# A change to a kernel

A Trainium2 kernel in raw Bass. Each change is traced through the code before it is run; then its result is given, and at the end why.

## The inputs

The reference program's inputs, by name, type and shape:

~~~text
x: float32 [1250, 512]
src: int32 [20000]
dst: int32 [20000]
L0_gnn_W: float32 [512, 512]
L0_gnn_a: float32 [1024, 1]
L0_gnn_base_w: float32 [512, 512]
L0_gnn_spline_w: float32 [512, 512, 8]
L1_gnn_W: float32 [3, 512, 512]
L1_gnn_b: float32 [3, 512]
L1_gnn_gamma: float32 [3, 512]
L1_gnn_beta: float32 [3, 512]
~~~

## The kernel

This version passes the check below. Parts that the changes do not touch are left out, as marked.

~~~python
from contextlib import ExitStack
import concourse.bass as bass
from concourse import mybir
F32 = mybir.dt.float32
F32R = mybir.dt.float32r
F16 = mybir.dt.float16
I32 = mybir.dt.int32
ALU = mybir.AluOpType
ACT = mybir.ActivationFunctionType
AX = mybir.AxisListType.X
P = 128
N = 1250
D = 512
E = 20000
LAYERS = 3
NT = -(-N // P)
NP = NT * P
DC = D // P
NG = 3
G = 418
NGP = NG * G
TAIL = N - (NT - 1) * P
LASTG = N - (NG - 1) * G
HALF = NP // 2
HB = HALF // 2
SUB = P // 2
STEPS = NP // SUB
WIN = 10
CHUNKS = 160
WINDOWS = CHUNKS // WIN
EP = CHUNKS * P
NO_NODE = 4096
ROWS = 125
ROWLEN = E // ROWS
SPL = 8
KB = SPL + 1
BLK = DC * D
INV_STEP = 2.5
LEAK = 0.2
EPS = 1e-5
PAIR = 2
UNITS = KB * DC // PAIR
SUNITS = SPL * DC // PAIR
RING = 6
EARLY = 2
AHEAD = 4
YB = 4
def build(nc, x, xT, src_c, dst_c, dst_flat, W, a, wk, gwT, gvec, outT):
    x1_dram = nc.dram_tensor("x1_scratch", (D, N), F32, kind="Internal").ap()
    with ExitStack() as ctx:
        def sem(name):
            return ctx.enter_context(nc.semaphore(name))
        base = 16512
        used = {}
        def at(name, col, shape, dt):
            size = 1
            for s in shape:
                size *= s
            size = size * (2 if dt == F16 else 4)
            used[name] = (col, col + -(-size // 4))
            return nc.alloc_sbuf_tensor_at(name, [P, *shape], dt, offset=base + 4 * col)
        Z1, Z2, Z3, Z4, Z5 = 0, 12800, 31232, 36352, 50432
        CT = at("CT", Z1, [NT, NP], F16)
# ... lines 64 to 66 left out
        XT = at("XT", Z1, [DC, NGP], F32)
        CF = at("CF", Z1, [NT, NP], F32R)
        WKf = at("WKf", Z2, [KB, BLK], F32)
        WKh = at("WKh", Z2, [KB, 2, BLK], F16)
        XH = at("XH", Z2, [DC, NP], F32R)
        XL = at("XL", Z2 + 5120, [DC, NP], F32R)
        GWf = at("GWf", Z2 + 10240, [DC, D], F32)
        GWH = at("GWH", Z2 + 12288, [DC, D], F32R)
        GWL = at("GWL", Z2 + 14336, [DC, D], F32R)
        C9 = at("C9", Z2 + 16384, [NP], F16)
        XR = at("XR", Z2, [DC, NGP], F32)
        hx = at("hx", Z3, [NT, D], F32)
        EX = at("EX", Z3, [3, NP], F32)
        EX1 = at("EX1", Z3 + 3 * NP, [NP], F32)
        AGG = at("AGG", Z3, [DC, NGP], F32)
        Z = at("Z", Z3, [DC, NGP], F32)
        hH = at("hH", Z4, [NT, D], F16)
        hL = at("hL", Z4 + 2560, [NT, D], F16)
        OS = at("OS", Z4 + 5120, [2, WIN, HALF], F16)
        AL = at("AL", Z4 + 5120, [NT, NP], F16)
        U = at("U", Z4 + 5120, [NP], F32)
        SCR = at("SCR", Z4 + 6400, [NP], F32)
        MSK = at("MSK", Z4 + 7680, [2, NP], F16)
        DG = at("DG", Z4 + 8960, [2, NT, P], F32)
        DG2 = at("DG2", Z4 + 11520, [NT, P], F32)
        OD = at("OD", Z4 + 11520, [2, P, WIN], F16)
        WAB = at("WAB", Z4 + 12800, [2, D], F32)
        PQ = at("PQ", Z4 + 11520, [2, NP], F32)
        WS = at("WS", Z4 + 11520, [2, BLK // 2], F32)
        UC = PAIR * G
        kv, ka, kb, kc01, kd = (at(f"k{n}", Z4 + i * 2 * UC, [2, UC], F32) for i, n in enumerate("vabcd"))
        kc2 = at("kc2", Z1 + DC * NGP, [UC], F32)
        kc = [kc01[:, 0, :], kc01[:, 1, :], kc2[:, :]]
        BHL = at("BHL", Z4 + 10 * UC, [RING, 2, PAIR, G], F16)
# ... lines 101 to 106 left out
        YH = at("YH", Z4, [NT, D], F32R)
        YL = at("YL", Z4 + 5120, [NT, D], F32R)
        z5 = [Z5]
        def small(name, shape, dt=F32):
            h = at(name, z5[0], shape, dt)
            z5[0] = -(-used[name][1] // 8) * 8
            return h
# ... lines 114 to 126 left out
        cen = small("cen", [SPL])
        tiny = small("tiny", [2])
        mv = small("mv", [3, NT])
# ... lines 130 to 134 left out
        wsc = small("wsc", [4])
# ... lines 136 to 141 left out
        dvb = small("dvb", [NP])
# ... lines 143 to 153 left out
        JC = at("JC", Z4 + 5120, [STEPS, CHUNKS], F32)
        JW = at("JW", Z4 + 2560, [2 * DC, D], F16)
        JH = at("JH", Z4 + 5120, [2 * NT, D], F16)
        dsti2 = at("dsti2", Z4, [CHUNKS], I32)
        rowd = at("rowd", Z4 + 160, [ROWLEN], F32)
        DVD = at("DVD", dvb_at, [NT, P], F32)
        tot = at("tot", Z4 + 320, [4, STEPS + 2], F32)
        RDN = at("RDN", Z4 + 13568, [G], F32)
        bank = ctx.enter_context(nc.psum_tensor("bank", [P, 8, 512], F32))
        LNQ = [lnq[:, :], lnq1[:, :]]
        WSR = [WS[:, 0, :], WS[:, 1, :], WS3[:, :]]
# ... lines 165 to 194 left out
        dvb_set = sem("dvb_set")
# ... lines 196 to 199 left out
        dv_spread = sem("dv_spread")
# ... lines 201 to 224 left out
        agg_out = sem("agg_out")
# ... lines 226 to 233 left out
        k_abs = sem("k_abs")
        k_clip = sem("k_clip")
        k_sq = sem("k_sq")
        k_cubea = sem("k_cubea")
        k_cubeb = sem("k_cubeb")
        k_val = sem("k_val")
        k_silu = sem("k_silu")
        k_high = sem("k_high")
        k_low = sem("k_low")
        k_used = sem("k_used")
        kan_copied = sem("kan_copied")
# ... lines 245 to 260 left out
        y_low = sem("y_low")
        z_done = sem("z_done")
        z_out = sem("z_out")
# ... lines 264 to 268 left out
        def each(ap, n):
            return bass.AP(ap.tensor, ap.offset, [ap.ap[0], [0, n], ap.ap[1]])
        def wide(ap, m):
            return bass.AP(ap.tensor, ap.offset, [ap.ap[0], ap.ap[1], [0, m]])
        block = ctx.enter_context(nc.Block())
        @block.sync
        def _(sp):
# ... lines 276 to 283 left out
            sp.dma_start(hx[:, 0:NT - 1, :], x[0:(NT - 1) * P, :].rearrange("(t p) d -> p t d", p=P)).then_inc(x_in, 16)
            sp.dma_start(hx[0:TAIL, NT - 1, :], x[(NT - 1) * P:N, :]).then_inc(x_in, 16)
            for i in range(KB):
                if i >= 1:
                    sp.wait_ge(wk_in, 16 * i)
                sp.dma_start(WKf[:, i, :].rearrange("p (c o) -> p c o", c=DC),
                             wk[i * D:(i + 1) * D, :].rearrange("(c p) o -> p c o", p=P)).then_inc(wk_in, 16)
            sp.dma_start(gpar[:, :, :, :], gvec).then_inc(gpar_in, 16)
            sp.wait_ge(agg_unit, (DC + 1) * NG)
            sp.dma_start(XT[:, :, 0:N], xT.rearrange("(c p) n -> p c n", p=P)).then_inc(xT_in, 16)
            for l in range(LAYERS):
                if l > 0:
                    sp.wait_ge(gw_low, l)
                else:
                    sp.wait_ge(k_used, (NG - 1) * UNITS + RING + PAIR * 6)
                sp.dma_start(GWf[:, :, :], gwT[l].rearrange("(c p) o -> p c o", p=P)).then_inc(gw_in, 16)
                if l == 0:
                    sp.wait_ge(kan_copied, NG + 1)
                    sp.dma_start(x1_dram.rearrange("(c p) n -> p c n", p=P), XT[:, :, 0:N]).then_inc(x1_out, 16)
            sp.wait_ge(y_done, LAYERS * NT)
            sp.wait_ge(x1_out, 16)
            sp.dma_start(XR[:, :, 0:N], x1_dram.rearrange("(c p) n -> p c n", p=P)).then_inc(xr_in, 16)
            for c in range(DC):
                sp.wait_ge(out_set, c + 1)
                sp.dma_start(outT[c * P:(c + 1) * P, :], Z[:, c, 0:N]).then_inc(stored, 16)
            sp.wait_ge(stored, 16 * DC)
        @block.gpsimd
        def _(pool):
# ... lines 312 to 323 left out
            for j in range(NT):
                pool.wait_ge(att_high, j + 1)
                nc.gpsimd.tensor_tensor(AL[:, j, :], EX[:, j % 3, :], CT[:, j, :], ALU.subtract).then_inc(att_low, 1)
            for n in range(2 * KB):
                pool.wait_ge(wk_scaled, 2 * (n // 2) + 2)
                pool.wait_ge(wk_high, n + 1)
                part = slice(n % 2 * (BLK // 2), (n % 2 + 1) * (BLK // 2))
                nc.gpsimd.tensor_tensor(WKh[:, n // 2, 1, part], WSR[n % 3], WKh[:, n // 2, 0, part], ALU.subtract
                                        ).then_inc(wk_low, 1)
            pool.wait_ge(dvc_set, 1)
            pool.wait_ge(wk_low, 2 * KB)
            nc.gpsimd.tensor_tensor(DVD[:, :, :], each(ident[:, :], NT), wide(dvc[:, :], P), ALU.mult
                                    ).then_inc(dv_diag, 1)
            pool.wait_ge(agg_unit, (DC + 1) * NG)
            nc.gpsimd.memset(XT[:, :, N:NGP], 0.0).then_inc(xpad_set, 1)
            with pool.Fori(0, NG) as g:
                for u in range(SUNITS):
                    pool.wait_ge(k_sq, g * SUNITS + (u + 1))
                    nc.gpsimd.tensor_tensor(kd[:, u % 2, :], kd[:, u % 2, :], kb[:, u % 2, :], ALU.mult
                                            ).then_inc(k_cubeb, 1)
            def split_weights(l):
                pool.wait_ge(gw_high, l + 1)
                nc.gpsimd.tensor_tensor(GWL[:, :, :], GWf[:, :, :], GWH[:, :, :].bitcast(F32), ALU.subtract
                                        ).then_inc(gw_low, 1)
            pool.wait_ge(k_used, (NG - 1) * UNITS + RING + PAIR * 8)
            split_weights(0)
            pool.wait_ge(k_used, NG * UNITS + RING)
            nc.gpsimd.memset(XH[:, :, NGP:NP].bitcast(F32), 0.0).then_inc(xpads_zero, 1)
            nc.gpsimd.memset(XL[:, :, NGP:NP].bitcast(F32), 0.0).then_inc(xpads_zero, 1)
            for t in range(NT):
                pool.wait_ge(cf_copied, t + 1)
                d = CF[:, t, t * P:(t + 1) * P]
                nc.gpsimd.tensor_tensor(d, d.bitcast(F32), ident[:, :], ALU.add).then_inc(cf_set, 1)
            for l in range(1, LAYERS):
                pool.wait_ge(y_done, NT * l)
                split_weights(l)
        @block.scalar
        def _(act):
            act.wait_ge(wa_spread, 1)
            nc.scalar.copy(WAB[:, :, :], bank[:, 4:6, :]).then_inc(wa_set, 1)
            def copy_sub(t, half, n):
                act.wait_ge(sub_counted, n + 2)
                for s in range(2):
                    src = bank[s * SUB:(s + 1) * SUB, 2 * half:2 * half + 2, 0:HB]
                    dst = CT[half * SUB:(half + 1) * SUB, t:t + 1, s * HALF:(s + 1) * HALF]
                    ins = nc.scalar.copy(dst.rearrange("p a (b c) -> p (a b) c", b=2), src)
                ins.then_inc(sub_copied, 1)
            def statistics(t):
                act.wait_ge(x_in, 32)
                act.wait_ge(wa_set, 1)
                for i in range(2):
                    nc.scalar.activation(bank[:, 4 + i, :], hx[:, t + i, :], ACT.Identity, accum_out=mv[:, 0, t + i:t + i + 1])
                act.drain()
                nc.scalar.mul(mv[:, 1, t:t + 2], mv[:, 0, t:t + 2], -1.0 / D)
                act.drain()
                for i in range(2):
                    nc.scalar.activation(bank[:, 4 + i, :], hx[:, t + i, :], ACT.Square, bias=mv[:, 1, t + i:t + i + 1],
                                         accum_out=mv[:, 2, t + i:t + i + 1])
                act.drain()
            def activations(t):
                act.wait_ge(ln_rows, 1)
                for i in (t, t + 1):
                    nc.scalar.activation(hx[:, i, :], hx[:, i, :], ACT.Relu, bias=lnr[:, 1, i:i + 1],
                                         scale=lnr[:, 0, i:i + 1]).then_inc(h_rows, 1)
                for i in (t, t + 1):
                    act.wait_ge(h_rows, i + 1)
                    nc.scalar.copy(hH[:, i, :], hx[:, i, :]).then_inc(h_high, 1)
# ... lines 391 to 428 left out
            def exponentials(j):
                if j >= 3:
                    act.wait_ge(att_low, j - 2)
                if j >= 2:
                    act.wait_ge(att_f32, j - 1)
                nc.scalar.activation(EX[:, j % 3, :], PQ[:, 0, :], ACT.Exp, bias=mx[:, 4, j:j + 1])
                nc.scalar.activation(EX2[j % 2], PQ[:, 1, :], ACT.Exp, bias=mx[:, 5, j:j + 1]).then_inc(exps, 1)
            exponentials(0)
            for j in range(NT):
                if j + 1 < NT:
                    exponentials(j + 1)
                act.wait_ge(att_f32, j + 1)
                nc.scalar.copy(CT[:, j, :], EX[:, j % 3, :]).then_inc(att_high, 1)
            act.wait_ge(wscale_set, 1)
            act.wait_ge(att_f32, NT)
            for i in range(KB):
                for n in (2 * i, 2 * i + 1):
                    if n >= 3:
                        act.wait_ge(wk_low, n - 2)
                    part = slice(n % 2 * (BLK // 2), (n % 2 + 1) * (BLK // 2))
                    nc.scalar.mul(WSR[n % 3], WKf[:, i, part], wsc[:, 0:1]).then_inc(wk_scaled, 1)
                for n in (2 * i, 2 * i + 1):
                    act.wait_ge(wk_scaled, n + 1)
                    part = slice(n % 2 * (BLK // 2), (n % 2 + 1) * (BLK // 2))
                    nc.scalar.copy(WKh[:, i, 0, part], WSR[n % 3]).then_inc(wk_high, 1)
            nc.scalar.activation(mv[:, 1, 0:1], tiny[:, 0:1], ACT.Abs)
            act.wait_ge(agg_out, NG * DC)
            with act.Fori(0, NG) as g:
                def distance(u):
                    act.wait_ge(agg_out, NG * DC)
                    src = AGG[:, PAIR * (u % 2):PAIR * (u % 2) + PAIR, bass.ds(g * G, G)]
                    nc.scalar.activation(kv[:, u % 2, :].rearrange("p (c n) -> p c n", c=PAIR), src, ACT.Abs,
                                         bias=cen[:, u // 2:u // 2 + 1], scale=INV_STEP).then_inc(k_abs, 1)
                def high(u):
                    act.wait_ge(k_used, g * UNITS + (u + 1))
                    nc.scalar.copy(BHL[:, u % RING, 0, :, :], kc[u % 3].rearrange("p (c n) -> p c n", c=PAIR)
                                   ).then_inc(k_high, 1)
                distance(0)
                for u in range(SUNITS):
                    if u + 1 < SUNITS:
                        distance(u + 1)
                    if u >= 2:
                        act.wait_ge(k_val, g * SUNITS + (u - 1))
                        high(u - 2)
                    act.wait_ge(k_clip, g * SUNITS + (u + 1))
                    act.wait_ge(k_low, g * UNITS + (u + 1))
                    nc.scalar.activation(kc[u % 3], ka[:, u % 2, :], ACT.Square, scale=(1.0 / 6.0) ** 0.5)
                    nc.scalar.activation(kd[:, u % 2, :], kb[:, u % 2, :], ACT.Square, scale=(4.0 / 6.0) ** 0.5
                                         ).then_inc(k_sq, 1)
                for u in range(SUNITS, UNITS):
                    act.wait_ge(k_low, g * UNITS + (u + 1))
                    act.wait_ge(k_val, g * SUNITS + (u - 1))
                    high(u - 2)
                    src = AGG[:, PAIR * (u % 2):PAIR * (u % 2) + PAIR, bass.ds(g * G, G)]
                    nc.scalar.activation(kc[u % 3].rearrange("p (c n) -> p c n", c=PAIR), src, ACT.Silu
                                         ).then_inc(k_silu, 1)
                for u in range(SUNITS, UNITS):
                    act.wait_ge(k_silu, g * (UNITS - SUNITS) + (u - SUNITS + 1))
                    high(u)
            def deviation(g):
                act.wait_ge(ln_var, g + 1)
                if g >= 2:
                    act.wait_ge(ln_y, g - 1)
                nc.scalar.activation(rst[:, g % 2, :], bank[:, 6 + g % 2, 0:G], ACT.Sqrt, bias=tiny[:, 1:2],
                                     scale=1.0 / D).then_inc(ln_std, 1)
            def high_part(g):
                act.wait_ge(ln_y, g + 1)
                nc.scalar.activation(XH[:, :, g * G:(g + 1) * G], AGG[:, :, g * G:(g + 1) * G], ACT.Relu
                                     ).then_inc(x_high, 1)
            def squared(g):
                act.wait_ge(ln_dev, g + 1)
                if g >= 2:
                    act.wait_ge(ln_sqadded, g - 1)
                nc.scalar.activation(sq2[:, 1 - g % 2, :, :], AGG[:, :, g * G:(g + 1) * G], ACT.Square).then_inc(ln_sqr, 1)
            nc.scalar.activation(wsc[:, 3:4], tiny[:, 0:1], ACT.Sqrt)
            act.wait_ge(dv_spread, 1)
            nc.scalar.copy(dvb[:, :], bank[:, 5:8, :].rearrange("p b c -> p (b c)")[:, 0:NP]).then_inc(dvb_set, 1)
# ... lines 506 to 508 left out
            act.wait_ge(k_used, (NG - 1) * UNITS + RING + PAIR * 7)
            nc.scalar.copy(GWH[:, :, :], GWf[:, :, :]).then_inc(gw_high, 1)
            deviation(0)
            deviation(1)
            act.wait_ge(k_used, NG * UNITS + RING)
            high_part(0)
            nc.scalar.copy(C9[:, :], C16[:, NT - 1, :]).then_inc(c9_set, 1)
            high_part(1)
            squared(2)
            deviation(2)
            def widen(t):
                act.wait_ge(c9_set, 1)
                act.wait_ge(x1_out, 16)
                act.wait_ge(ln_dev, NG)
                if t >= NT // 2:
                    act.wait_ge(cf_copied, t)
                src = C9[:, :] if t == NT - 1 else C16[:, t, :]
                nc.scalar.copy(CF[:, t, :], src).then_inc(cf_copied, 1)
            def feature_high(l, t):
                act.wait_ge(y_done, l * NT + (t + 1))
                nc.scalar.mul(YH[:, t, :], bank[:, t % YB, :], dvc[:, t:t + 1]).then_inc(y_high, 1)
# ... lines 530 to 556 left out
        def _(dve):
            V = nc.vector
            def diagonals(out, cols, done):
                n = out.shape[1]
                V.tensor_tensor(out, each(ident[:, :], n), wide(cols, P), ALU.mult).then_inc(done, 1)
            V.memset(ones[:, :], 1.0)
            V.memset(ones16[:, :], 1.0)
            V.memset(zero16[:, :], 0.0)
            V.memset(cnt[:, :], 0.0)
            for p in range(SPL):
                V.memset(cen[:, p:p + 1], 0.5 * SPL - 0.5 - p)
            V.memset(tiny[:, 0:1], 1e-30)
            V.memset(tiny[:, 1:2], EPS)
            dve.drain()
            V.memset(wsc[:, :], 0.0).then_inc(consts2_set, 1)
            for i, (free, n) in enumerate(((sub_counted, 2), (g_onehots_used, 2), (sub_copied, 2), (k_used, RING),
                                           (k_low, 3), (kan_copied, 1), (y_low, YB), (z_out, YB))):
# ... lines 574 to 627 left out
            def extract(first, step, buf, done):
                V.tensor_scalar(kwin[:, buf, :], key[:, bass.ds(first, WIN)], koff[:, bass.ds(step, 1)], None,
                                ALU.subtract)
                V.tensor_copy(swin[:, buf, :], srcm[:, bass.ds(first, WIN)]).then_inc(done, 1)
            def destination_rows(buf):
                V.tensor_tensor(OD[:, buf, :, :], iotaw[:, :, :], each(kwin[:, buf, :], P), ALU.is_equal)
            def source_rows(buf, k0, k1, ready):
                for k in range(k0, k1):
                    ins = V.tensor_scalar(OS[:, buf, k, :], iota[:, :], swin[:, buf, k:k + 1], None, ALU.is_equal)
                ins.then_inc(ready, 1)
            def row_scales():
                dve.wait_ge(ln_rowstd, 1)
                V.reciprocal(lnr[:, 0, :], lnr[:, 0, :])
                dve.drain()
                V.tensor_tensor(lnr[:, 1, :], mv[:, 1, :], lnr[:, 0, :], ALU.mult).then_inc(ln_rows, 1)
            bad = dve.value_load(ctl[0:1, STEPS:STEPS + 1], min_val=0, max_val=1 << 20)
            with dve.If(bad > 0):
                def every_window(d):
                    with dve.Fori(0, WINDOWS // 2) as w:
                        for buf in range(2):
                            n = (d * (WINDOWS // 2) + w) * 2 + buf
                            dve.wait_ge(g_onehots_used, n + 1)
                            extract(w * (2 * WIN) + buf * WIN, d, buf, g_window_set)
                            dve.wait_ge(g_window_set, n + 1)
                            destination_rows(buf)
                            source_rows(buf, 0, WIN // 2, g_onehots)
                            source_rows(buf, WIN // 2, WIN, g_onehots)
# ... lines 655 to 662 left out
                def one_window(t):
                    for half in range(2):
                        dve.wait_ge(sub_counted, t * 2 + (half + 1))
                        dve.wait_ge(window_set, t * 2 + (half + 1))
                        destination_rows(half)
                        source_rows(half, 0, WIN // 2, onehots)
                        first = dve.value_load(ctl[0:1, bass.ds(t * 2 + (half + 1), 1)], min_val=0, max_val=CHUNKS - WIN)
                        dve.drain()
                        extract(first, t * 2 + (half + 1), 1 - half, window_set)
                        source_rows(half, WIN // 2, WIN, onehots)
# ... lines 673 to 731 left out
            for g in range(NG):
# ... lines 733 to 739 left out
                for c in range(DC):
                    dve.wait_ge(agg_unit, u + 2 + c)
                    V.tensor_tensor(AGG[:, c, g * G:(g + 1) * G], bank[:, (u + 1 + c) % 8, 0:G], RDN[:, :], ALU.mult
                                    ).then_inc(agg_out, 1)
            dve.wait_ge(agg_unit, (DC + 1) * NG)
            def low(g, u):
                dve.wait_ge(k_high, g * UNITS + (u + 1))
                V.tensor_tensor(BHL[:, u % RING, 1, :, :].rearrange("p c n -> p (c n)"), kc[u % 3],
                                BHL[:, u % RING, 0, :, :].rearrange("p c n -> p (c n)"), ALU.subtract).then_inc(k_low, 1)
            def turn(g, u):
                v = (u - 1) % 2
                if u < SUNITS:
                    dve.wait_ge(k_abs, g * SUNITS + (u + 1))
                    V.tensor_scalar(ka[:, u % 2, :], kv[:, u % 2, :], 2.0, 2.0, ALU.min, ALU.subtract)
                    V.tensor_scalar(kb[:, u % 2, :], kv[:, u % 2, :], 1.0, 1.0, ALU.min, ALU.subtract
                                    ).then_inc(k_clip, 1)
                if u >= 1:
                    dve.wait_ge(k_sq, g * SUNITS + u)
                    V.tensor_tensor(kc[(u - 1) % 3], kc[(u - 1) % 3], ka[:, v, :], ALU.mult).then_inc(k_cubea, 1)
                if u >= 2:
                    low(g, u - 2)
                if u >= 1:
                    dve.wait_ge(k_cubea, g * SUNITS + u)
                    dve.wait_ge(k_cubeb, g * SUNITS + u)
                    V.tensor_tensor(kc[(u - 1) % 3], kd[:, v, :], kc[(u - 1) % 3], ALU.subtract).then_inc(k_val, 1)
            def copied(g):
                dve.wait_ge(k_used, g * UNITS + (UNITS + RING))
                dve.wait_ge(xT_in, 16)
                dve.wait_ge(xpad_set, 1)
                for c in range(DC):
                    xc = XT[:, c, bass.ds(g * G, G)]
                    ins = V.scalar_tensor_tensor(xc, bank[:, c, 0:G], wsc[:, 1:2], xc, ALU.mult, ALU.add)
                ins.then_inc(kan_copied, 1)
            def group(g, last):
                for u in range(AHEAD, SUNITS + 1):
                    turn(g, u)
                for u in range(SUNITS - 1, UNITS):
                    low(g, u)
                if not last:
                    for u in range(AHEAD):
                        turn(g + 1, u)
                if not last:
                    copied(g)
            for u in range(AHEAD):
                turn(0, u)
            with dve.Fori(0, NG - 1) as g:
                group(g, False)
            group(NG - 1, True)
            def chunk_sum(out, src, done):
                V.tensor_tensor(out, src[:, 0, :], src[:, 1, :], ALU.add)
                V.tensor_tensor(lnp[:, :], src[:, 2, :], src[:, 3, :], ALU.add)
                dve.drain()
                V.tensor_tensor(out, out, lnp[:, :], ALU.add).then_inc(done, 1)
                dve.drain()
            def added(g):
                if g >= 2:
                    dve.wait_ge(ln_sum, g - 1)
                chunk_sum(lnx[:, g % 2, :], XT[:, :, g * G:(g + 1) * G], ln_added)
            def centered(g):
                dve.wait_ge(ln_sum, g + 1)
                for c in range(DC):
                    ins = V.scalar_tensor_tensor(AGG[:, c, g * G:(g + 1) * G], bank[:, 4 + g % 2, 0:G], -1.0 / D,
                                                 XT[:, c, g * G:(g + 1) * G], ALU.mult, ALU.add)
                ins.then_inc(ln_dev, 1)
            def squares_added(g):
                dve.wait_ge(ln_sqr, g + 1)
                if g >= 2:
                    dve.wait_ge(ln_var, g - 1)
                chunk_sum(LNQ[g % 2], sq2[:, 1 - g % 2, :, :], ln_sqadded)
            def inverse(g):
                dve.wait_ge(ln_std, g + 1)
                V.reciprocal(rst[:, g % 2, :], rst[:, g % 2, :]).then_inc(ln_inv, 1)
            def normalized(g):
                dve.wait_ge(ln_inv, g + 1)
                for c in range(DC):
                    y = AGG[:, c, g * G:(g + 1) * G]
                    ins = V.tensor_tensor(y, y, rst[:, g % 2, :], ALU.mult)
                ins.then_inc(ln_y, 1)
            def split_low(g):
                dve.wait_ge(x_high, g + 1)
                y = slice(g * G, (g + 1) * G)
                V.scalar_tensor_tensor(XL[:, :, y], AGG[:, :, y], 0.0, XH[:, :, y].bitcast(F32), ALU.max, ALU.subtract
                                       ).then_inc(x_low, 1)
            def feature_low(l, t):
                dve.wait_ge(y_high, l * NT + (t + 1))
                V.scalar_tensor_tensor(YL[:, t, :], bank[:, t % YB, :], dvc[:, t:t + 1], YH[:, t, :].bitcast(F32),
                                       ALU.mult, ALU.subtract).then_inc(y_low, 1)
# ... lines 827 to 850 left out
            def finish(l, c, last):
                if last:
                    dve.wait_ge(xr_in, 16)
                    dve.wait_ge(relu_set, l * DC + (c + 1))
                    V.tensor_tensor(Z[:, c, 0:N], Z[:, c, 0:N], XR[:, c, 0:N], ALU.add).then_inc(out_set, 1)
                else:
                    dve.wait_ge(x_high, l * DC + (NG + c + 1))
                    V.tensor_tensor(XL[:, c, 0:NGP], Z[:, c, :], XH[:, c, 0:NGP].bitcast(F32), ALU.subtract
                                    ).then_inc(x_low, 1)
# ... lines 860 to 890 left out
        def _(pe):
# ... lines 892 to 895 left out
            def spread(b0, dg, n, done=None):
                for i in range(n):
                    ins = mm(bank[:, b0 + i // 4, (i % 4) * P:(i % 4 + 1) * P], ones[:, :], dg[:, i, :],
                             start=True, stop=True)
                if done is not None:
                    ins.then_inc(done, 1)
# ... lines 902 to 904 left out
            def count(half, buf, n, ready, used, start, stop):
                for k in range(WIN):
                    if k % (WIN // 2) == 0:
                        pe.wait_ge(ready, n * 2 + (k // (WIN // 2) + 1))
                    for b in range(2):
                        ins = mm(bank[:, 2 * half + b, 0:HB], OD[:, buf, :, k], OS[:, buf, k, b * HB:(b + 1) * HB],
                                 start=(start and k == 0), stop=(stop and k == WIN - 1))
                return ins.then_inc(used, 1)
# ... lines 913 to 960 left out
            def attend(g, k, j):
                cols = slice(g * G, (g + 1) * G)
                if k == 0:
                    parts = [(ones16[:, :], CT), (ones16[:, :], AL)]
                else:
                    fh, fl = (h[:, j, (k - 1) * P:k * P] for h in (hH, hL))
                    parts = [(fh, CT), (fh, AL), (fl, CT)]
                for i, (lhs, m) in enumerate(parts):
                    ins = mm(bank[:, ((DC + 1) * g + k) % 8, 0:G], lhs, m[:, j, cols],
                             start=(j == 0 and i == 0), stop=(j == NT - 1 and i == len(parts) - 1))
                if j == NT - 1:
                    ins.then_inc(agg_unit, 1)
# ... lines 973 to 990 left out
            def means(g):
                pe.wait_ge(ln_added, g + 1)
                if g >= 2:
                    pe.wait_ge(ln_dev, g - 1)
                mm(bank[:, 4 + g % 2, 0:G], ones[:, :], lnx[:, g % 2, :], start=True, stop=True).then_inc(ln_sum, 1)
            def variances(g):
                pe.wait_ge(ln_sqadded, g + 1)
                if g >= 2:
                    pe.wait_ge(ln_std, g - 1)
                mm(bank[:, 6 + g % 2, 0:G], ones[:, :], LNQ[g % 2], start=True, stop=True).then_inc(ln_var, 1)
            def units(g, last):
                for u in range(UNITS):
                    pe.wait_ge(k_low, g * UNITS + (u + 4))
                    if u == 0:
                        pe.wait_ge(kan_copied, g + 1)
                    for o in range(DC):
                        for q in range(PAIR):
                            wcol = (PAIR * (u % 2) + q) * D + o * P
                            wh, wl = (WKh[:, u // 2, i, wcol:wcol + P] for i in range(2))
                            bh, bl = (BHL[:, u % RING, i, q, :] for i in range(2))
                            for i, (lhs, rhs) in enumerate(((wh, bh), (wh, bl), (wl, bh))):
                                ins = mm(bank[:, o, 0:G], lhs, rhs, start=(u == 0 and q == 0 and i == 0),
                                         stop=(u == UNITS - 1 and q == PAIR - 1 and i == 2))
                    ins.then_inc(k_used, 1)
                    if last and u == UNITS - 5:
                        pe.wait_ge(dvb_set, 1)
                        means(0)
                        means(1)
                    if last and u == UNITS - 3:
                        variances(0)
                        variances(1)
            with pe.Fori(0, NG - 1) as g:
                units(g, False)
            units(NG - 1, True)
            means(2)
            pe.wait_ge(xpads_zero, 2)
            pe.wait_ge(kan_copied, NG + 1)
            def feature(t, c):
                xh, xl = (X[:, c, t * P:(t + 1) * P] for X in (XH, XL))
                for i, (lhs, rhs) in enumerate(((xh, GWH), (xh, GWL), (xl, GWH))):
                    ins = mm(bank[:, t % YB, :], lhs, rhs[:, c, :], start=(c == 0 and i == 0),
                             stop=(c == DC - 1 and i == 2))
                if c == DC - 1:
                    ins.then_inc(y_done, 1)
            def layer(l, first):
                pe.wait_ge(gw_low, l + 1)
# ... lines 1037 to 1066 left out
_ORDER = ["x", "xT", "src_c", "dst_c", "dst_flat", "W", "a", "wk", "gwT", "gvec"]
def kernel(**inputs):
# ... lines 1069 to 1072 left out
    src = np.pad(i["src"], (0, EP - E))
# ... lines 1074 to 1089 left out
    aps = [nc.dram_tensor(f"in_{k}", arrays[k].shape, mybir.dt.from_np(arrays[k].dtype), kind="ExternalInput").ap()
           for k in _ORDER]
    out = nc.dram_tensor("outT", (D, N), F32, kind="ExternalOutput").ap()
# ... lines 1093 to 1096 left out
~~~

## The check

Each version is built for the chip and then run in the instruction-level simulator with its race detector on. The run must end, and the outputs must be finite and agree with the reference within bounds. A version can fail by a data race, a semaphore race, a deadlock, NaN or inf, wrong values, a read of memory that it has not written, or a refusal by the build. The simulator fills memory that was never written with NaN and refuses most reads of bytes that still belong to an earlier tile.

## Change 1, to the kernel above

~~~diff
--- before.py
+++ after.py
@@ -40,10 +40,11 @@
 EPS = 1e-5
 PAIR = 2
 UNITS = KB * DC // PAIR
-SUNITS = SPL * DC // PAIR
+HALVES = DC // PAIR
+TWINS = SPL // 2
+TURNS = TWINS * HALVES
 RING = 6
 EARLY = 2
-AHEAD = 4
 YB = 4
 def build(nc, x, xT, src_c, dst_c, dst_flat, W, a, wk, gwT, gvec, outT):
     x1_dram = nc.dram_tensor("x1_scratch", (D, N), F32, kind="Internal").ap()
@@ -72,8 +73,8 @@
         XL = at("XL", Z2 + 5120, [DC, NP], F32R)
         GWf = at("GWf", Z2 + 10240, [DC, D], F32)
         GWH = at("GWH", Z2 + 12288, [DC, D], F32R)
-        GWL = at("GWL", Z2 + 14336, [DC, D], F32R)
-        C9 = at("C9", Z2 + 16384, [NP], F16)
+        GWL = at("GWL", Z2 + 16384, [DC, D], F32R)
+        C9 = at("C9", Z2 + 14336, [NP], F16)
         XR = at("XR", Z2, [DC, NGP], F32)
         hx = at("hx", Z3, [NT, D], F32)
         EX = at("EX", Z3, [3, NP], F32)
@@ -94,10 +95,11 @@
         PQ = at("PQ", Z4 + 11520, [2, NP], F32)
         WS = at("WS", Z4 + 11520, [2, BLK // 2], F32)
         UC = PAIR * G
-        kv, ka, kb, kc01, kd = (at(f"k{n}", Z4 + i * 2 * UC, [2, UC], F32) for i, n in enumerate("vabcd"))
-        kc2 = at("kc2", Z1 + DC * NGP, [UC], F32)
-        kc = [kc01[:, 0, :], kc01[:, 1, :], kc2[:, :]]
-        BHL = at("BHL", Z4 + 10 * UC, [RING, 2, PAIR, G], F16)
+        kx = at("kx", Z4, [9, UC], F32)
+        kr, ka, ks, kb = kx[:, 0:3, :], kx[:, 3:5, :], kx[:, 5:7, :], kx[:, 7:9, :]
+        kh = [at("kh0", Z4 + 7528, [2, UC], F16)[:, :, :], at("kh1", Z1 + DC * NGP, [2, UC], F16)[:, :, :]]
+        km = at("km", Z1 + DC * NGP + 840, [UC], F16)
+        BHL = at("BHL", Z4 + 8368, [RING, 2, PAIR, G], F16)
         sq2 = at("sq2", Z4, [2, DC, G], F32)
         lnx = at("lnx", Z4 + 2 * DC * G, [2, G], F32)
         lnp = at("lnp", Z4 + 2 * DC * G + 840, [G], F32)
@@ -231,13 +233,15 @@
         wk_scaled = sem("wk_scaled")
         wk_high = sem("wk_high")
         wk_low = sem("wk_low")
-        k_abs = sem("k_abs")
+        k_far = sem("k_far")
+        k_near = sem("k_near")
         k_clip = sem("k_clip")
         k_sq = sem("k_sq")
-        k_cubea = sem("k_cubea")
-        k_cubeb = sem("k_cubeb")
+        k_cube = sem("k_cube")
+        k_mask = sem("k_mask")
+        k_upper = sem("k_upper")
+        k_lower = sem("k_lower")
         k_val = sem("k_val")
-        k_silu = sem("k_silu")
         k_high = sem("k_high")
         k_low = sem("k_low")
         k_used = sem("k_used")
@@ -295,7 +299,7 @@
                 if l > 0:
                     sp.wait_ge(gw_low, l)
                 else:
-                    sp.wait_ge(k_used, (NG - 1) * UNITS + RING + PAIR * 6)
+                    sp.wait_ge(k_used, (NG - 1) * UNITS + RING + HALVES + 2 * 2 * HALVES)
                 sp.dma_start(GWf[:, :, :], gwT[l].rearrange("(c p) o -> p c o", p=P)).then_inc(gw_in, 16)
                 if l == 0:
                     sp.wait_ge(kan_copied, NG + 1)
@@ -336,16 +340,10 @@
                                     ).then_inc(dv_diag, 1)
             pool.wait_ge(agg_unit, (DC + 1) * NG)
             nc.gpsimd.memset(XT[:, :, N:NGP], 0.0).then_inc(xpad_set, 1)
-            with pool.Fori(0, NG) as g:
-                for u in range(SUNITS):
-                    pool.wait_ge(k_sq, g * SUNITS + (u + 1))
-                    nc.gpsimd.tensor_tensor(kd[:, u % 2, :], kd[:, u % 2, :], kb[:, u % 2, :], ALU.mult
-                                            ).then_inc(k_cubeb, 1)
             def split_weights(l):
                 pool.wait_ge(gw_high, l + 1)
                 nc.gpsimd.tensor_tensor(GWL[:, :, :], GWf[:, :, :], GWH[:, :, :].bitcast(F32), ALU.subtract
                                         ).then_inc(gw_low, 1)
-            pool.wait_ge(k_used, (NG - 1) * UNITS + RING + PAIR * 8)
             split_weights(0)
             pool.wait_ge(k_used, NG * UNITS + RING)
             nc.gpsimd.memset(XH[:, :, NGP:NP].bitcast(F32), 0.0).then_inc(xpads_zero, 1)
@@ -451,40 +449,77 @@
                     act.wait_ge(wk_scaled, n + 1)
                     part = slice(n % 2 * (BLK // 2), (n % 2 + 1) * (BLK // 2))
                     nc.scalar.copy(WKh[:, i, 0, part], WSR[n % 3]).then_inc(wk_high, 1)
-            nc.scalar.activation(mv[:, 1, 0:1], tiny[:, 0:1], ACT.Abs)
+            nc.scalar.activation(mv[:, 1, 0:1], tiny[:, 0:1], ACT.Silu)
+            act.wait_ge(dv_spread, 1)
+            nc.scalar.copy(dvb[:, :], bank[:, 5:8, :].rearrange("p b c -> p (b c)")[:, 0:NP]).then_inc(dvb_set, 1)
+            def agg_half(g, h):
+                return AGG[:, PAIR * h:PAIR * h + PAIR, g * G:(g + 1) * G]
+            def as_half(ap):
+                return ap.rearrange("p (c n) -> p c n", c=PAIR)
+            def middle(n):
+                g, j, h = n // TURNS, n % TURNS // HALVES, n % HALVES
+                if n >= 3:
+                    act.wait_ge(k_cube, n - 2)
+                nc.scalar.activation(as_half(kr[:, n % 3, :]), agg_half(g, h), ACT.Abs, bias=cen[:, j:j + 1],
+                                     scale=INV_STEP).then_inc(k_far, 1)
+            def nearest(n):
+                act.wait_ge(k_far, n + 1)
+                nc.scalar.activation(kr[:, n % 3, :], kr[:, n % 3, :], ACT.Abs, bias=cen[:, 4:5]).then_inc(k_near, 1)
+            def clipped(n):
+                act.wait_ge(k_near, n + 1)
+                if n >= 2:
+                    act.wait_ge(k_cube, n - 1)
+                nc.scalar.activation(ka[:, n % 2, :], kr[:, n % 3, :], ACT.Relu, bias=cen[:, 5:6], scale=-1.0)
+                nc.scalar.activation(kr[:, n % 3, :], kr[:, n % 3, :], ACT.Relu, bias=cen[:, 6:7], scale=-1.0
+                                     ).then_inc(k_clip, 1)
+            def squares_of(n, i):
+                act.wait_ge(k_clip, n + 1)
+                if i >= 2:
+                    act.wait_ge(k_low, i - 1)
+                nc.scalar.activation(ks[:, i % 2, :], ka[:, n % 2, :], ACT.Square, scale=(1.0 / 6.0) ** 0.5)
+                if n >= 2:
+                    act.wait_ge(k_val, i - 1)
+                nc.scalar.activation(kb[:, n % 2, :], kr[:, n % 3, :], ACT.Square, scale=(4.0 / 6.0) ** 0.5
+                                     ).then_inc(k_sq, 1)
+            def silu_of(g, h, i):
+                if i >= 2:
+                    act.wait_ge(k_low, i - 1)
+                nc.scalar.activation(as_half(ks[:, i % 2, :]), agg_half(g, h), ACT.Silu).then_inc(k_val, 1)
+            def high(i):
+                g, m = divmod(i, HALVES + TURNS)
+                act.wait_ge(k_val, i + 1)
+                if m < HALVES:
+                    act.wait_ge(k_used, g * UNITS + m + 1)
+                    nc.scalar.copy(BHL[:, m % RING, 0, :, :], as_half(ks[:, i % 2, :])).then_inc(k_high, 1)
+                else:
+                    n = g * TURNS + m - HALVES
+                    if n >= 2:
+                        act.wait_ge(k_lower, n - 1)
+                    nc.scalar.copy(kh[n % 2][:, 0, :], ks[:, i % 2, :]).then_inc(k_high, 1)
             act.wait_ge(agg_out, NG * DC)
-            with act.Fori(0, NG) as g:
-                def distance(u):
-                    act.wait_ge(agg_out, NG * DC)
-                    src = AGG[:, PAIR * (u % 2):PAIR * (u % 2) + PAIR, bass.ds(g * G, G)]
-                    nc.scalar.activation(kv[:, u % 2, :].rearrange("p (c n) -> p c n", c=PAIR), src, ACT.Abs,
-                                         bias=cen[:, u // 2:u // 2 + 1], scale=INV_STEP).then_inc(k_abs, 1)
-                def high(u):
-                    act.wait_ge(k_used, g * UNITS + (u + 1))
-                    nc.scalar.copy(BHL[:, u % RING, 0, :, :], kc[u % 3].rearrange("p (c n) -> p c n", c=PAIR)
-                                   ).then_inc(k_high, 1)
-                distance(0)
-                for u in range(SUNITS):
-                    if u + 1 < SUNITS:
-                        distance(u + 1)
-                    if u >= 2:
-                        act.wait_ge(k_val, g * SUNITS + (u - 1))
-                        high(u - 2)
-                    act.wait_ge(k_clip, g * SUNITS + (u + 1))
-                    act.wait_ge(k_low, g * UNITS + (u + 1))
-                    nc.scalar.activation(kc[u % 3], ka[:, u % 2, :], ACT.Square, scale=(1.0 / 6.0) ** 0.5)
-                    nc.scalar.activation(kd[:, u % 2, :], kb[:, u % 2, :], ACT.Square, scale=(4.0 / 6.0) ** 0.5
-                                         ).then_inc(k_sq, 1)
-                for u in range(SUNITS, UNITS):
-                    act.wait_ge(k_low, g * UNITS + (u + 1))
-                    act.wait_ge(k_val, g * SUNITS + (u - 1))
-                    high(u - 2)
-                    src = AGG[:, PAIR * (u % 2):PAIR * (u % 2) + PAIR, bass.ds(g * G, G)]
-                    nc.scalar.activation(kc[u % 3].rearrange("p (c n) -> p c n", c=PAIR), src, ACT.Silu
-                                         ).then_inc(k_silu, 1)
-                for u in range(SUNITS, UNITS):
-                    act.wait_ge(k_silu, g * (UNITS - SUNITS) + (u - SUNITS + 1))
-                    high(u)
+            for g in range(NG):
+                for h in range(HALVES):
+                    i = g * (HALVES + TURNS) + h
+                    silu_of(g, h, i)
+                    if g == 0:
+                        middle(h)
+                    if i >= 1:
+                        high(i - 1)
+                    if g == 0:
+                        nearest(h)
+                if g == 0:
+                    clipped(0)
+                for t in range(TURNS):
+                    n, i = g * TURNS + t, g * (HALVES + TURNS) + HALVES + t
+                    squares_of(n, i)
+                    if n + 1 < NG * TURNS:
+                        clipped(n + 1)
+                    if n + 2 < NG * TURNS:
+                        middle(n + 2)
+                    high(i - 1)
+                    if n + 2 < NG * TURNS:
+                        nearest(n + 2)
+            high(NG * (HALVES + TURNS) - 1)
             def deviation(g):
                 act.wait_ge(ln_var, g + 1)
                 if g >= 2:
@@ -501,12 +536,10 @@
                     act.wait_ge(ln_sqadded, g - 1)
                 nc.scalar.activation(sq2[:, 1 - g % 2, :, :], AGG[:, :, g * G:(g + 1) * G], ACT.Square).then_inc(ln_sqr, 1)
             nc.scalar.activation(wsc[:, 3:4], tiny[:, 0:1], ACT.Sqrt)
-            act.wait_ge(dv_spread, 1)
-            nc.scalar.copy(dvb[:, :], bank[:, 5:8, :].rearrange("p b c -> p (b c)")[:, 0:NP]).then_inc(dvb_set, 1)
             squared(0)
             squared(1)
             act.wait_ge(gw_in, 16)
-            act.wait_ge(k_used, (NG - 1) * UNITS + RING + PAIR * 7)
+            act.wait_ge(k_used, (NG - 1) * UNITS + RING + HALVES + 3 * 2 * HALVES)
             nc.scalar.copy(GWH[:, :, :], GWf[:, :, :]).then_inc(gw_high, 1)
             deviation(0)
             deviation(1)
@@ -563,14 +596,14 @@
             V.memset(ones16[:, :], 1.0)
             V.memset(zero16[:, :], 0.0)
             V.memset(cnt[:, :], 0.0)
-            for p in range(SPL):
-                V.memset(cen[:, p:p + 1], 0.5 * SPL - 0.5 - p)
+            for k, v in enumerate([1.5 - j for j in range(TWINS)] + [-2.0, 2.0, 1.0]):
+                V.memset(cen[:, k:k + 1], v)
             V.memset(tiny[:, 0:1], 1e-30)
             V.memset(tiny[:, 1:2], EPS)
             dve.drain()
             V.memset(wsc[:, :], 0.0).then_inc(consts2_set, 1)
             for i, (free, n) in enumerate(((sub_counted, 2), (g_onehots_used, 2), (sub_copied, 2), (k_used, RING),
-                                           (k_low, 3), (kan_copied, 1), (y_low, YB), (z_out, YB))):
+                                           (kan_copied, 1), (y_low, YB), (z_out, YB))):
                 V.memset(junk[:, i:i + 1], 0.0).then_inc(free, n)
             dve.wait_ge(edges_in, 48)
             V.tensor_copy(dstf[:, :], dsti[:, :])
@@ -742,49 +775,81 @@
                     V.tensor_tensor(AGG[:, c, g * G:(g + 1) * G], bank[:, (u + 1 + c) % 8, 0:G], RDN[:, :], ALU.mult
                                     ).then_inc(agg_out, 1)
             dve.wait_ge(agg_unit, (DC + 1) * NG)
-            def low(g, u):
-                dve.wait_ge(k_high, g * UNITS + (u + 1))
-                V.tensor_tensor(BHL[:, u % RING, 1, :, :].rearrange("p c n -> p (c n)"), kc[u % 3],
-                                BHL[:, u % RING, 0, :, :].rearrange("p c n -> p (c n)"), ALU.subtract).then_inc(k_low, 1)
-            def turn(g, u):
-                v = (u - 1) % 2
-                if u < SUNITS:
-                    dve.wait_ge(k_abs, g * SUNITS + (u + 1))
-                    V.tensor_scalar(ka[:, u % 2, :], kv[:, u % 2, :], 2.0, 2.0, ALU.min, ALU.subtract)
-                    V.tensor_scalar(kb[:, u % 2, :], kv[:, u % 2, :], 1.0, 1.0, ALU.min, ALU.subtract
-                                    ).then_inc(k_clip, 1)
-                if u >= 1:
-                    dve.wait_ge(k_sq, g * SUNITS + u)
-                    V.tensor_tensor(kc[(u - 1) % 3], kc[(u - 1) % 3], ka[:, v, :], ALU.mult).then_inc(k_cubea, 1)
-                if u >= 2:
-                    low(g, u - 2)
-                if u >= 1:
-                    dve.wait_ge(k_cubea, g * SUNITS + u)
-                    dve.wait_ge(k_cubeb, g * SUNITS + u)
-                    V.tensor_tensor(kc[(u - 1) % 3], kd[:, v, :], kc[(u - 1) % 3], ALU.subtract).then_inc(k_val, 1)
+            def flat(ap):
+                return ap.rearrange("p c n -> p (c n)")
+            def cube_outer(n, i):
+                dve.wait_ge(k_sq, n + 1)
+                V.tensor_tensor(ks[:, i % 2, :], ka[:, n % 2, :], ks[:, i % 2, :], ALU.mult)
+            def cube_inner(n):
+                V.tensor_tensor(kb[:, n % 2, :], kr[:, n % 3, :], kb[:, n % 2, :], ALU.mult).then_inc(k_cube, 1)
+            def spline(n, i):
+                dve.wait_ge(k_cube, n + 1)
+                V.tensor_tensor(ks[:, i % 2, :], ks[:, i % 2, :], kb[:, n % 2, :], ALU.subtract).then_inc(k_val, 1)
+            def above(n):
+                g, j, h = n // TURNS, n % TURNS // HALVES, n % HALVES
+                V.tensor_scalar(km[:, :].rearrange("p (c n) -> p c n", c=PAIR),
+                                AGG[:, PAIR * h:PAIR * h + PAIR, g * G:(g + 1) * G], (j - 1.5) / INV_STEP, None,
+                                ALU.is_ge).then_inc(k_mask, 1)
+            def low(i):
+                m = i % (HALVES + TURNS)
+                dve.wait_ge(k_high, i + 1)
+                if m < HALVES:
+                    V.tensor_tensor(flat(BHL[:, m % RING, 1, :, :]), ks[:, i % 2, :], flat(BHL[:, m % RING, 0, :, :]),
+                                    ALU.subtract).then_inc(k_low, 1)
+                else:
+                    n = i // (HALVES + TURNS) * TURNS + m - HALVES
+                    V.tensor_tensor(kh[n % 2][:, 1, :], ks[:, i % 2, :], kh[n % 2][:, 0, :], ALU.subtract
+                                    ).then_inc(k_low, 1)
+            def both(u):
+                return BHL[:, u % RING, :, :, :].rearrange("p i c n -> p i (c n)")
+            def upper(n, i):
+                u = n // TURNS * UNITS + HALVES + 2 * (n % TURNS)
+                dve.wait_ge(k_low, i + 1)
+                dve.wait_ge(k_mask, n + 1)
+                dve.wait_ge(k_used, u + 1)
+                mask = bass.AP(km[:, :].tensor, km[:, :].offset, [km[:, :].ap[0], [0, 2], km[:, :].ap[1]])
+                V.tensor_tensor(both(u), kh[n % 2], mask, ALU.mult).then_inc(k_upper, 1)
+            def lower(n):
+                u = n // TURNS * UNITS + HALVES + 2 * (n % TURNS)
+                dve.wait_ge(k_upper, n + 1)
+                dve.wait_ge(k_used, u + 2)
+                V.tensor_tensor(both(u + 1), kh[n % 2], both(u), ALU.subtract).then_inc(k_lower, 1)
             def copied(g):
                 dve.wait_ge(k_used, g * UNITS + (UNITS + RING))
                 dve.wait_ge(xT_in, 16)
                 dve.wait_ge(xpad_set, 1)
                 for c in range(DC):
-                    xc = XT[:, c, bass.ds(g * G, G)]
-                    ins = V.scalar_tensor_tensor(xc, bank[:, c, 0:G], wsc[:, 1:2], xc, ALU.mult, ALU.add)
+                    xc = XT[:, c, g * G:(g + 1) * G]
+                    ins = V.scalar_tensor_tensor(xc, bank[:, 4 * (g % 2) + c, 0:G], wsc[:, 1:2], xc, ALU.mult, ALU.add)
                 ins.then_inc(kan_copied, 1)
-            def group(g, last):
-                for u in range(AHEAD, SUNITS + 1):
-                    turn(g, u)
-                for u in range(SUNITS - 1, UNITS):
-                    low(g, u)
-                if not last:
-                    for u in range(AHEAD):
-                        turn(g + 1, u)
-                if not last:
-                    copied(g)
-            for u in range(AHEAD):
-                turn(0, u)
-            with dve.Fori(0, NG - 1) as g:
-                group(g, False)
-            group(NG - 1, True)
+            for g in range(NG):
+                for h in range(HALVES):
+                    i = g * (HALVES + TURNS) + h
+                    if h == 0 and g >= 1:
+                        above(g * TURNS - 1)
+                        low(i - 1)
+                        upper(g * TURNS - 1, i - 1)
+                        lower(g * TURNS - 1)
+                    elif h >= 1:
+                        low(i - 1)
+                for t in range(TURNS):
+                    n, i = g * TURNS + t, g * (HALVES + TURNS) + HALVES + t
+                    if t == TURNS // 2 and g >= 1:
+                        copied(g - 1)
+                    cube_outer(n, i)
+                    if t >= 1:
+                        above(n - 1)
+                    low(i - 1)
+                    cube_inner(n)
+                    if t >= 1:
+                        upper(n - 1, i - 1)
+                    spline(n, i)
+                    if t >= 1:
+                        lower(n - 1)
+            above(NG * TURNS - 1)
+            low(NG * (HALVES + TURNS) - 1)
+            upper(NG * TURNS - 1, NG * (HALVES + TURNS) - 1)
+            lower(NG * TURNS - 1)
             def chunk_sum(out, src, done):
                 V.tensor_tensor(out, src[:, 0, :], src[:, 1, :], ALU.add)
                 V.tensor_tensor(lnp[:, :], src[:, 2, :], src[:, 3, :], ALU.add)
@@ -998,30 +1063,38 @@
                 if g >= 2:
                     pe.wait_ge(ln_std, g - 1)
                 mm(bank[:, 6 + g % 2, 0:G], ones[:, :], LNQ[g % 2], start=True, stop=True).then_inc(ln_var, 1)
-            def units(g, last):
-                for u in range(UNITS):
-                    pe.wait_ge(k_low, g * UNITS + (u + 4))
-                    if u == 0:
-                        pe.wait_ge(kan_copied, g + 1)
-                    for o in range(DC):
-                        for q in range(PAIR):
-                            wcol = (PAIR * (u % 2) + q) * D + o * P
-                            wh, wl = (WKh[:, u // 2, i, wcol:wcol + P] for i in range(2))
-                            bh, bl = (BHL[:, u % RING, i, q, :] for i in range(2))
-                            for i, (lhs, rhs) in enumerate(((wh, bh), (wh, bl), (wl, bh))):
-                                ins = mm(bank[:, o, 0:G], lhs, rhs, start=(u == 0 and q == 0 and i == 0),
-                                         stop=(u == UNITS - 1 and q == PAIR - 1 and i == 2))
-                    ins.then_inc(k_used, 1)
-                    if last and u == UNITS - 5:
-                        pe.wait_ge(dvb_set, 1)
+            def unit(g, u, p, h):
+                for o in range(DC):
+                    for q in range(PAIR):
+                        wcol = (PAIR * h + q) * D + o * P
+                        wh, wl = (WKh[:, p, i, wcol:wcol + P] for i in range(2))
+                        bh, bl = (BHL[:, u % RING, i, q, :] for i in range(2))
+                        for i, (lhs, rhs) in enumerate(((wh, bh), (wh, bl), (wl, bh))):
+                            ins = mm(bank[:, 4 * (g % 2) + o, 0:G], lhs, rhs, start=(u == 0 and q == 0 and i == 0),
+                                     stop=(u == UNITS - 1 and q == PAIR - 1 and i == 2))
+                ins.then_inc(k_used, 1)
+            for g in range(NG):
+                last = g == NG - 1
+                if g == 1:
+                    pe.wait_ge(dvb_set, 1)
+                if g >= 2:
+                    pe.wait_ge(kan_copied, g)
+                for h in range(HALVES):
+                    pe.wait_ge(k_low, g * (HALVES + TURNS) + h + 1)
+                    unit(g, h, SPL, h)
+                for t in range(TURNS):
+                    j, h = divmod(t, HALVES)
+                    u = HALVES + 2 * t
+                    pe.wait_ge(k_upper, g * TURNS + t + 1)
+                    unit(g, u, j + TWINS, h)
+                    pe.wait_ge(k_lower, g * TURNS + t + 1)
+                    unit(g, u + 1, j, h)
+                    if last and t == TURNS - 3:
                         means(0)
                         means(1)
-                    if last and u == UNITS - 3:
+                    if last and t == TURNS - 2:
                         variances(0)
                         variances(1)
-            with pe.Fori(0, NG - 1) as g:
-                units(g, False)
-            units(NG - 1, True)
             means(2)
             pe.wait_ge(xpads_zero, 2)
             pe.wait_ge(kan_copied, NG + 1)
~~~

### Trace

1. Hunks in order.
- Constants: `SUNITS` and `AHEAD` go; `HALVES`=2, `TWINS`=4, `TURNS`=8 arrive. `UNITS` stays 18 = 2 + 2·8.
- `GWL` and `C9` swap places in Z2.
- `kv..kd` become `kx` (9 rows of 836 words, viewed as kr 3, ka 2, ks 2, kb 2); `kh0`, `kh1`, `km` are new; BHL moves 8 words.
- Semaphores: `k_far`, `k_near`, `k_cube`, `k_mask`, `k_upper`, `k_lower` arrive; `k_abs`, `k_cubea`, `k_cubeb`, `k_silu` go. `k_val` stays.
- SP: new `k_used` threshold for GWf. Pool: cube loop and one wait go.
- ACT: spline loop rewritten and unrolled; the dvb copy moves earlier.
- DVE: new `cen` values, no free `k_low` increments, new spline stages, `copied` moved.
- PE: groups alternate banks 0-3 and 4-7; new waits.

2. Arithmetic. The old value is (2-v)+³/6 - 4(1-v)+³/6 with v = |2.5x+3.5-p|. With m = 2.5x+1.5-j, `middle` gives |m|, `nearest` gives ||m|-2|, which is v for p=j+4 when m≥0 and for p=j when m<0. The other twin is then at distance at least 2, so zero. `clipped` makes (2-r)+ and (1-r)+ through cen[5]=2 and cen[6]=1. The mask `>= (j - 1.5) / INV_STEP` is m≥0. PE uses `j + TWINS` for `upper` and `j` for `lower`. The mathematics agrees.

3. Space. kx is 7524 words, kh0 covers 7528..8364, BHL covers 8368 + 5016 = 13384, below RDN at 13568. kh1 is Z1+5016..5852 and km 5856..6274, above XT's 5016 words and under CT's 6400. CT's last readers are the attend matmuls. ACT's writes follow `agg_out` 12, and DVE's `km` write follows `agg_unit` 15. GWL ends at Z2+18432 = Z3. No overlap that is live.

4. Is WKh overwritten too early? Row p is 2048 words from Z2+2048p. GWf is p=5: SP waits 36+6+2+8=52, and turns 0-3 use p 4,0,5,1, so it is spent. GWH is p=6: ACT waits 56, which is turns 0-5, with p=6 used at t=4,5. GWL is p=8, the silu weights, used by the group's first units. C9 is p=7, written after `NG * UNITS + RING`. All closed by those waits.

5. dvb. `act.wait_ge(dv_spread, 1)` precedes the earlier copy, so the PSUM it reads exists and DVD, which shares dvb's bytes, has been read. PE waits `dvb_set` at g=1 before banks 4-7. PE's lines around the spread are left out, so its position is not checked. Group 2 on banks 0-3 waits `kan_copied` 2, which is the initial 1 plus `copied(0)`.

6. Can PE's early `means(0)` stall the last turns? PE stops after t=5 with k_used = 6+36+2+12 = 56. `lower(23)` on DVE needs u+2 with u=52, that is 54. So DVE reaches `added(0)`. Its lnx lies over ka[1], already read by `cube_outer(23)` on DVE itself. No cycle.

7. First trips of the new ACT/DVE loop. ACT: silu(0), middle(0), nearest(0), silu(1), middle(1), `high(0)` on k_val 1, nearest(1), clipped(0), `squares_of(0,2)` needing k_low 1. DVE's `low(0)` needs k_high 1, given. DVE then takes `cube_outer(0,2)` on k_sq 1, and `low(1)` needs `high(1)`, which ACT issues after squares. No deadlock. In group 0, silu(0) and silu(1) are ordered before spline(2), which hangs on `k_sq`.

8. `k_val` now has two incrementers: `ACT.Silu).then_inc(k_val, 1)` on ACT and `ALU.subtract).then_inc(k_val, 1)` in `spline` on DVE. Its waiters assume increment i is item i: `act.wait_ge(k_val, i + 1)`. Is silu(10), the first of group 1, ordered after spline for i=9, the last of group 0?

ACT at g=1, h=0 issues `silu_of(g, h, i)` with i=10, then `high(i - 1)` with i=9. silu(10) waits only `act.wait_ge(k_low, i - 1)`, that is k_low ≥ 9, which is low(8).

DVE at t=7 (n=7, i=9) runs: `cube_outer(7,9)`, `above(6)`, `low(8)`, `cube_inner(7)`, `upper(6,8)`, `spline(7,9)`. So low(8) comes before spline(9), with two large operations between. Nothing else in silu(10) needs spline(9).

9. Values. When low(8) is done, k_val holds silu 0,1 (2) and splines 2..8 (7), total 9. ACT may run silu(10) at once, raising k_val to 10 while spline(9) has not run. `high(9)` then finds `k_val >= 10` met by the wrong increment. Its other wait is `k_lower >= 6`, lower(5), issued at the end of t=6 and so already past.

`high(9)` would copy ks[1] to kh[1] before or during `spline(7, 9)`, which rewrites ks[1] in place. In the other order spline(9) brings 10 and the wait is met properly. So the wait can be met by either of two unordered increments, and the data access behind it is unordered too.

10. Is there a hidden order through ACT's own queue? Before silu(10) ACT issued `squares_of(7,9)`, clipped(8), middle(9), `high(8)` and nearest(9). `high(8)` needs k_val 9, spline(8), not spline(9). `middle(9)` needs k_cube 7, cube_inner(6). None depends on spline(9). The old code kept silu on its own `k_silu`, so this mixing is new. DVE semaphore waits cannot help, since DVE does not wait before spline(9) for silu(10) either.

11. Timing makes it likely rather than remote. Silu over 836 columns takes about 0.9 µs by the Trainium skill's ScalarE figures. DVE still has `cube_inner`, a 1672-element `upper` and the spline, so silu(10) tends to finish first. The same pattern recurs at i=20 against spline(19). `squares_of(8,12)` with k_val ≥ 11 has the same ambiguity in principle.

12. Other places, briefly. Ring waits u+1 and u+2 match RING=6, and 18 is a multiple of 6, so slots agree across groups. kr reuse is held by k_cube n-2 and ka by n-1. kh reuse is held by `k_lower` n-1. Operands are SBUF fp16/fp32 on DVE and ACT, and bank reads have one PSUM input each.

13. Weighing. The fault sits at the boundary of groups 0 and 1: `k_val` is raised by ACT's silu(10) and DVE's spline(9) with no order between them, and `high(9)` waits for the count. The semaphore condition is met before the stale read of ks[1], and it exists on every schedule, while the data race and the wrong values follow it. The forecast is a semaphore race on `k_val`, with a data race on `ks` next in likelihood.

Verdict before the run: it fails with a semaphore race (chance of passing: 5 in 100).

### Result

The version failed with a semaphore race.

~~~text
SemaphoreRace: DVE (I-2094) increments semaphore 175:k_val from 10 to 11 and is not ordered after Activation (I-868)'s wait for it >= 10, which can be met by Activation (I-866) (incremented it to 10) and also by this update: on hardware the wait may pass after either.
~~~

## Trying a fix

Steps 8 and 9 found it: 866 is `silu_of` for item 10, 2094 is `spline(7, 9)`, and 868 is the wait in `high(9)`. Splines and silus need separate counts, including the `k_val` wait in `squares_of`, named in step 11.

~~~diff
--- before.py
+++ after.py
@@ -243,4 +243,5 @@
         k_lower = sem("k_lower")
         k_val = sem("k_val")
+        k_silu = sem("k_silu")
         k_high = sem("k_high")
         k_low = sem("k_low")
@@ -479,5 +480,5 @@
                 nc.scalar.activation(ks[:, i % 2, :], ka[:, n % 2, :], ACT.Square, scale=(1.0 / 6.0) ** 0.5)
                 if n >= 2:
-                    act.wait_ge(k_val, i - 1)
+                    act.wait_ge(k_val, n - 1)
                 nc.scalar.activation(kb[:, n % 2, :], kr[:, n % 3, :], ACT.Square, scale=(4.0 / 6.0) ** 0.5
                                      ).then_inc(k_sq, 1)
@@ -485,13 +486,14 @@
                 if i >= 2:
                     act.wait_ge(k_low, i - 1)
-                nc.scalar.activation(as_half(ks[:, i % 2, :]), agg_half(g, h), ACT.Silu).then_inc(k_val, 1)
+                nc.scalar.activation(as_half(ks[:, i % 2, :]), agg_half(g, h), ACT.Silu).then_inc(k_silu, 1)
             def high(i):
                 g, m = divmod(i, HALVES + TURNS)
-                act.wait_ge(k_val, i + 1)
                 if m < HALVES:
+                    act.wait_ge(k_silu, g * HALVES + m + 1)
                     act.wait_ge(k_used, g * UNITS + m + 1)
                     nc.scalar.copy(BHL[:, m % RING, 0, :, :], as_half(ks[:, i % 2, :])).then_inc(k_high, 1)
                 else:
                     n = g * TURNS + m - HALVES
+                    act.wait_ge(k_val, n + 1)
                     if n >= 2:
                         act.wait_ge(k_lower, n - 1)
~~~

Each count now has one engine raising it in order. `high(9)` waits for `k_val` 8, which only `spline(7, 9)` supplies; `high(10)` waits for `k_silu` 3. In `squares_of`, `n - 1` names the spline that last read the same half of `kb`. The new risks are one more semaphore and a wrong count; neither shows in the printed lines. A second fault in left-out lines around the layer statistics or the spread remains possible, but a pass is likelier. Chance of passing: 80 in 100.

The patched version passed the check.

The pass confirms that separate counts remove the race; the patched version was not run on a chip. The patch cures the fault and adds no order beyond what the data needs: `high(9)` must follow `spline(7, 9)`, because it reads what that writes. It gives up no part of the change and costs one semaphore. The edit to `squares_of` was not tested alone. The printed code shows no other place to mend.

## Why change 1 failed

The rule is that a wait for a count must not be satisfiable by an increment that is ordered neither after the wait nor after the increments it was meant to count. The message states it for this wait. The first kernel kept silu on `k_silu`, so that only DVE raised `k_val`.

A chip could be harmed: `high(9)` could copy `ks[1]` while `spline(7, 9)` rewrites it, and the Trainium skill's architecture page calls unsynchronised concurrent access a real hazard. No run showed corrupted values.

The trace in hindsight. Steps 8 to 10 decided it, with the wait on `k_low` 9 and DVE's order of work.

Step 11 is false in "`squares_of(8,12)` with k_val ≥ 11 has the same ambiguity in principle". silu(11) comes earlier on ACT and waits for `k_low` 10, which is low(9), issued on DVE after spline(9). Eight splines and silus 0, 1 and 10 make the 11 increments that this wait counts, and `spline(8, 12)` of group 1 follows it through `k_sq`.

The result settles that silu(10) can come before spline(9). The data race on `ks` named in step 13 was not reported; the patched version orders that copy by `k_val` at `n + 1`. Step 5 rested partly on left-out lines, and the later pass raised no complaint there.

To carry over. When a change lets a second engine increment a semaphore whose waits count items, check at each boundary whether one engine's next increment can overtake the other's last one; if it can, order the two increments or give each engine its own semaphore.
